# A change to a kernel

A Trainium2 kernel in raw Bass. Each change is traced through the code before it is run; then its result is given, and at the end why.

## The inputs

From the reference program:

~~~python
kernel_name = 'mk_perceiver_d2_seqx_r4_be23e5'
~~~

The reference program's inputs, by name, type and shape:

~~~text
x: float32 [32, 32, 256]
ctx_1024: float32 [32, 257, 256]
L0_xattn_w_q: float32 [256, 256]
L0_xattn_w_k: float32 [256, 256]
L0_xattn_w_v: float32 [256, 256]
L0_xattn_w_o: float32 [256, 256]
L0_xattn_b_o: float32 [256]
L0_attn_norm_w: float32 [256]
L0_attn_W_in: float32 [1024, 256]
L0_attn_conv_w: float32 [512, 1, 4]
L0_attn_conv_b: float32 [512]
L0_attn_W_x: float32 [192, 512]
L0_attn_W_dt: float32 [512, 64]
L0_attn_b_dt: float32 [512]
L0_attn_A_log: float32 [512, 64]
L0_attn_Dp: float32 [512]
L0_attn_W_out: float32 [256, 512]
L0_ffn_g1: float32 [256]
L0_ffn_g2: float32 [256]
L0_ffn_Wq: float32 [256, 256]
L0_ffn_Wkc: float32 [64, 256]
L0_ffn_Wvc: float32 [64, 256]
L0_ffn_Wo: float32 [256, 256]
L0_ffn_Wr: float32 [8, 256]
L0_ffn_expert_bias: float32 [8]
L0_ffn_sW1: float32 [256, 256]
L0_ffn_sW2: float32 [256, 256]
L0_ffn_sW3: float32 [256, 256]
L0_ffn_eW1: float32 [8, 256, 256]
L0_ffn_eW2: float32 [8, 256, 256]
L0_ffn_eW3: float32 [8, 256, 256]
L1_attn_Wq: float32 [256, 256]
L1_attn_Wk: float32 [256, 256]
L1_attn_Wv: float32 [256, 256]
L1_attn_conv_q: float32 [256, 4]
L1_attn_conv_k: float32 [256, 4]
L1_attn_conv_v: float32 [256, 4]
L1_attn_W_init: float32 [1, 16, 16, 16]
L1_attn_ln_gamma: float32 [16]
L1_attn_ln_beta: float32 [16]
L1_attn_Wg: float32 [256, 256]
L1_attn_Wo: float32 [256, 256]
L1_ffn_gate_w: float32 [256, 8]
L1_ffn_gate_b: float32 [8]
L1_ffn_w1: float32 [8, 256, 512]
L1_ffn_b1: float32 [8, 512]
L1_ffn_w2: float32 [8, 512, 256]
L1_ffn_b2: float32 [8, 256]
~~~

## The kernel

This version passes the check below. Parts that the changes do not touch are left out, as marked.

~~~python
from contextlib import ExitStack
import concourse.bass as bass
import numpy as np
from concourse import mybir
ALU = mybir.AluOpType
ACT = mybir.ActivationFunctionType
AX = mybir.AxisListType
F32 = mybir.dt.float32
BF16 = mybir.dt.bfloat16
U32 = mybir.dt.uint32
P = 128
B = 32
L = 32
T = B * L
D = 256
DC = D // P
HALF = 512
NH = T // HALF
TT = T // P
SK = 257
XH = 16
DK = D // XH
HPC = P // DK
DI = 512
IC = DI // P
NS = 64
# ... lines 27 to 30 left out
NORMS = [(0, "xn", 2), (1, "mn", 2), (1, "mr", 0), (2, "fn", 2), (2, "fr", 0), (2, "f2", 0), (3, "dn", 2),
         (4, "tn", 2), (5, "gn", 2)]
DENSE = [(0, "xq", 4, 0, 4), (0, "xw", 4, 0, 0), (1, "mi", 8, 0, 8), (1, "mo", 4, 0, 0),
# ... lines 34 to 41 stand in the diff
         + [(1, "once_3", "m_ea", 1), (1, "once_4", "m_eat", 1), (1, "once_5", "m_eaev", 1)]
         + [(stage, f"turn_{n}", name, events) for n, (name, events, later) in enumerate(TURNS)
            for stage, name, events in ((1, name, events), (4, later, 0))]
         + [(2, f"slot_wt{j}", f"fe_wt{j}", 32 * (E // 2 + j)) for j in range(2)]
         + [(3, f"slot_ctx{j}", f"d_ctx{j}", 16 * (TT // 2)) for j in range(2)]
         + [(3, "tile_qblk", "d_ms", TT), (3, "tile_norm", "d_tm", TT), (3, "tile_rec", "d_add", TT)]
         + [(3, "once_3", "d_m2", 1), (3, "once_4", "d_bb", 1), (3, "once_5", "d_tsq", 1)]
# ... lines 49 to 55 stand in the diff
        self.nc, self.ctx, self.made, self.base = nc, ctx, {}, {}
        self.count = {}
        for stage, n, means in NORMS:
            if stage >= first:
                for kind, events in (("in", 1), ("mean", means), ("xc", means), ("sq", NH), ("var", NH), ("sd", NH), ("rec", NH), ("bc", NH),
                                     ("out", NH if means else NH * DC)):
                    self.add(f"{n}_{kind}", f"norm_{kind}", events)
        for stage, n, groups, a, d in DENSE:
            if stage >= first:
                for kind, events in (("mm", groups), ("ev_a", a), ("ev_d", d)):
                    self.add(f"{n}_{kind}", f"dense_{kind}", events)
# ... lines 67 to 78 left out
    def at(self, name, n):
        return self[name], self.base.get(name, (name, 0))[1] + n
class Chain:
    def __init__(self, eng, sem):
        self.eng, self.sem, self.n = eng, sem, 0
    def link(self, ins):
        self.n += 1
        ins.then_inc(self.sem, 1)
        self.eng.wait_ge(self.sem, self.n)
# ... lines 88 to 92 left out
def build(nc, A, out, first=0, last=5):
    ctx = ExitStack()
    with ctx:
        S = Sems(nc, ctx, first)
        ar = ctx.enter_context(nc.sbuf_tensor("arena", [P, 51 * 1024], F32))
        ps = ctx.enter_context(nc.psum_tensor("ps", [P, 8, HALF], F32))
        dist = nc.dram_tensor("dist", (3, T, 87), F32, kind="Internal").ap()
        def view(off, *shape):
            n = int(np.prod(shape))
            v = ar[:, off:off + n]
            if len(shape) == 1:
                return v
            names = "abcd"[:len(shape)]
            return v.rearrange(f"p ({' '.join(names)}) -> p {' '.join(names)}", **dict(zip(names, shape)))
        def bview(off, *shape):
            n = int(np.prod(shape))
            v = ar[:, off:off + (n + 1) // 2].bitcast(BF16)
            if len(shape) == 1:
                return v
            names = "abcd"[:len(shape)]
            return v.rearrange(f"p ({' '.join(names)}) -> p {' '.join(names)}", **dict(zip(names, shape)))
        K = 1024
        xT = view(0, DC, T)
        CONST = 44 * K
        EXTRA = 46 * K + 64
        ident = view(CONST, P)
# ... lines 119 to 124 left out
        U = [view(2 * K * n, DC, T) for n in range(23)]
# ... lines 126 to 128 left out
        def load(sp, name, *pairs, shared=None):
            if shared:
                S.add(name, shared, 16 * len(pairs))
            for dst, src in pairs:
                sp.dma_start(dst, src).then_inc(S[name], 16)
            dma_n[name] = 16 * len(pairs)
        def half(v, c, h):
            return v[:, c, h * HALF:(h + 1) * HALF]
# ... lines 137 to 148 left out
        def norm_pe(pe, name, src, sq, rms=False):
# ... lines 150 to 169 left out
        def norm_act(act, name, src, sq, eps_n, rms=False):
            for h in range(NH):
# ... lines 172 to 175 left out
                nc.scalar.activation(sq[:, :, h * HALF:(h + 1) * HALF], src[:, :, h * HALF:(h + 1) * HALF],
                                     ACT.Square).then_inc(S[f"{name}_sq"], 1)
            for h in range(NH):
                act.wait_ge(*S.at(f"{name}_var", h + 1))
                nc.scalar.activation(n_sd[:, 4 * h:4 * h + 4], ps[:, h, 4 * h:4 * h + 4], ACT.Sqrt,
                                     bias=eps[:, eps_n:eps_n + 1]).then_inc(S[f"{name}_sd"], 1)
        def norm_dve(ch, name, src, xc, dst, rms=False, gain=None):
            dve = ch.eng
            if not rms:
                for h in range(NH):
                    dve.wait_ge(*S.at(f"{name}_mean", h + 1))
                    sl = slice(h * HALF, (h + 1) * HALF)
                    nc.vector.tensor_tensor(xc[:, :, sl], src[:, :, sl],
                                            ps[:, h:h + 1, :].broadcast_to([P, DC, HALF]),
                                            ALU.subtract).then_inc(S[f"{name}_xc"], 1)
# ... lines 191 to 332 left out
        def x_act(act):
            act.wait_ge(*S.at("ld_const", dma_n["ld_const"]))
            norm_act(act, "xn", Xn, Xo, 0)
            def keys(b, j):
                act.wait_ge(*S.at("x_k", b + 1))
                nc.scalar.copy(x0["kT"][j], ps[:, 4:6, 0:SK]).then_inc(S["x_kev"], 1)
            def exps(b, j):
                act.wait_ge(*S.at("x_max", b + 1))
                for g in range(4):
                    nc.scalar.activation(x0["p"][j][:, g, :], ps[:, g, 0:SK], ACT.Exp,
                                         bias=x0["st"][j][:, 0, g:g + 1],
                                         accum_out=x0["st"][j][:, 1, g:g + 1]).then_inc(S["x_exp"], 1)
            def turned(b):
                act.wait_ge(*S.at("x_pt", 2 * b + 1))
                act.wait_ge(*S.at("x_or", b + 1))
                nc.scalar.copy(x0["pT"][:, 0, :], ps[:, 4, :]).then_inc(S["x_pt0ev"], 1)
# ... lines 349 to 362 left out
        def x_dve(ch):
# ... lines 364 to 419 left out
            for g in range(4):
                nc.vector.tensor_tensor(x0["spread"][:, g], x0["plast"][:, g, :].unsqueeze(2).broadcast_to([P, B, L]),
                                        x0["own"].unsqueeze(1).broadcast_to([P, B, L]), ALU.mult).then_inc(S["x_spread"], 1)
# ... lines 423 to 465 left out
            normed(B - 1, 1)
        m_xm = view(6 * K, IC, T)
        m_z = view(10 * K, IC, T)
# ... lines 469 to 475 stand in the diff
        m_wdt = view(23 * K + 512, DI)
        m_win = view(42 * K, DC, 2 * DI)
        SM = CONST + 512
        m_wout = view(SM, IC, D)
        m_a = view(SM + 1024, IC, NS)
        m_cw = view(SM + 1280, IC, KW)
        m_cb1, m_dp, m_nw = (view(SM + 1296 + 4 * n, IC) for n in range(3))
        m_diag = view(EXTRA, IC, KW, P)
        SEQS = 2
        PAIRS = B // SEQS
        GROUPS = 4
        GP = PAIRS // GROUPS
        TAIL = EXTRA + 2048
        m_C = view(TAIL, PAIRS * L * SEQS + 32)
        m_EA = view(TAIL + 1056, DI)
# ... lines 491 to 501 stand in the diff
        m_row = view(34 * K, 2, CH, DI)
        m_h = view(6 * K, 2, 2, 2, DI)
        m_xa = view(26 * K, 2, 2, 2, DI)
        YS = 16
        m_ys = view(30 * K, 2, DI)
        m_yt = view(18 * K, TT, DI)
        m_yg = view(22 * K, IC, T)
        STEPS = GROUPS * L
        SHARE = 256
# ... lines 511 to 515 left out
        m_pos = {x: k for k, x in enumerate(m_order)}
        m_used = {x: k + 1 for k, x in enumerate(x for x in m_order if x[0] != "l")}
        m_turn = {x[1]: k for k, x in enumerate(x for x in m_order if x[0] == "r")}
        m_rows = nc.dram_tensor("m_rows", (2, B, L, DI), F32, kind="Internal").ap()
        m_bd = nc.dram_tensor("m_bd", (B, L, NS), F32, kind="Internal").ap()
# ... lines 521 to 526 stand in the diff
            load(sp, "ld_m0", (m_cw, A["L0_attn_conv_w"]))
            load(sp, "ld_m", (m_cb1, A["L0_attn_conv_b"]), (m_dp, A["L0_attn_Dp"]),
                 (m_a, A["L0_attn_A_log"]), (m_wx, A["L0_attn_W_x"]), (m_wdt[0:64], A["L0_attn_W_dt"]),
                 (m_wout, A["L0_attn_W_out"]))
            with nc.allow_non_contiguous_dma(reason="the bias as one row"):
                load(sp, "ld_mb", (m_wdt[64:65].rearrange("p (c q) -> p c q", c=IC),
                                   A["L0_attn_b_dt"].rearrange("q c -> c q").unsqueeze(0)))
            def keep_b(h):
                sp.wait_ge(*S.at("m_bev", h + 1))
                sp.dma_start(m_bd[16 * h:16 * h + 16].rearrange("(q s) t n -> (s t) q n", s=4),
                             m_Btok[:, 4 * h:4 * h + 4]).then_inc(S[f"m_st{h}"], 16)
            def keep_row(ty, q):
                if ty == 0 and q % 2:
# ... lines 540 to 548 stand in the diff
                    sp.wait_ge(*S.at("m_blk0", 2))
                if c >= 2:
                    sp.wait_ge(*S.at("m_fill", m_pos["d1", CH * (c - 2) + CH - 1] + 1))
                for s in range(SEQS):
                    for ty in range(2):
                        src = m_rows[ty, 8 * g:8 * g + 8, CH * k:CH * k + CH].rearrange("(j s) t d -> s j (t d)", s=SEQS)[s]
                        sp.dma_start(strided(m_row[:, buf].rearrange("p t d -> p (t d)"), 2 * ty + s),
                                     src).then_inc(S[f"m_row{buf}"], 16)
                    src = m_bd[8 * g:8 * g + 8, CH * k:CH * k + CH].rearrange("(j s) t n -> s j t n", s=SEQS)[s]
                    dst = strided(m_blk[:, buf, :, s, :], 2 + s)
                    sp.dma_start(dst, src).then_inc(S[f"m_blk{buf + 1}"], 16)
# ... lines 560 to 595 left out
        def bank_of(h, i):
            return 4 * h + (i + 3) % 4
        def m_pe(pe):
# ... lines 599 to 602 left out
            dense_pe(pe, "mi", [(P, [(m_win[:, k, m * P:(m + 1) * P], half(U[2], k, h)) for k in range(DC)])
                                for h in range(NH) for m in range(IC)], "d" * 8, list(range(8)))
            def product(bank, rows, pairs, done):
                for k, (lhsT, rhs) in enumerate(pairs):
# ... lines 607 to 669 stand in the diff
            pe.wait_ge(*S.at("m_selok", 1))
            def room(x):
                k = m_pos[x]
                if k >= 3:
                    gone = m_order[k - 3]
                    if gone[0] == "l":
                        pe.wait_ge(*S.at("m_lus", m_turn[gone[1]] + 1))
# ... lines 677 to 679 left out
            def spread(bank, weights, n, u, start=True):
                for jj in range(2):
                    r = slice(32 * (2 * u + jj), 32 * (2 * u + jj) + 32)
                    mm = nc.tensor.matmul(ps[:, bank + jj, :], weights[r], m_row[r, n // CH % 2, n % CH, :],
                                          start=start, stop=True)
                mm.then_inc(S["m_fill"], 1)
            sel = m_sel.rearrange("p s n -> p (s n)")
            def rates(n):
                arrived(n)
# ... lines 689 to 697 stand in the diff
                spread(room((f"d{u}", n)), m_blk[:, n // CH % 2, n % CH].rearrange("p s n -> p (s n)"), n, u)
            came = set()
            def arrived(n):
# ... lines 701 to 739 left out
            for h in range(NH):
                pe.wait_ge(*S.at("m_gate", 2 * h + 2))
                for m in range(DC):
                    product(2 * h + m, P, [(m_wout[:, k, m * P:(m + 1) * P], half(m_yg, k, h)) for k in range(IC)],
                            "mo_mm")
        def m_act(act):
            act.wait_ge(*S.at("ld_m0", dma_n["ld_m0"]))
            for c in range(IC):
                for j in range(KW):
                    nc.scalar.activation(m_diag[:, c, j, :], ident, ACT.Copy,
                                         scale=m_cw[:, c, j:j + 1]).then_inc(S["m_taps"], 1)
            norm_act(act, "mn", U[1], U[2], 0)
            act.wait_ge(*S.at("mn_out", 2))
# ... lines 753 to 777 stand in the diff
                    nc.scalar.activation(m_delta[:, q, :], ps[:, bank_of(h, i), :], ACT.Relu).then_inc(S["md_ev"], 1)
# ... lines 779 to 797 stand in the diff
                nc.scalar.activation(m_xa[:, 0, n % 2], m_xa[:, 0, n % 2], ACT.Exp, scale=-1.0).then_inc(S["m_dec"], 1)
            def decay_log(n):
                act.wait_ge(*S.at("m_fill", m_pos["l", n] + 1))
                if n >= 2:
                    act.wait_ge(*S.at("m_use", m_used["d1", n - 2]))
                bank = ring(m_pos["l", n])
                nc.scalar.activation(m_xa[:, 1, n % 2], ps[:, bank:bank + 2, :], ACT.Exp).then_inc(S["m_lus"], 1)
                act.wait_ge(*S.at("m_lus", m_turn[n] + 1))
                nc.scalar.activation(m_xa[:, 1, n % 2], m_xa[:, 1, n % 2], ACT.Exp, scale=-1.0).then_inc(S["m_dec"], 1)
            def keep(v):
# ... lines 808 to 810 left out
                nc.scalar.copy(m_ys[:, v % 2], ps[:, 6 + v % 2, :]).then_inc(S["m_yev"], 1)
            decay(1)
            decay_log(1)
            for n in range(STEPS):
                if rated(n + 2):
                    decay(n + 2)
                    decay_log(n + 2)
# ... lines 818 to 825 stand in the diff
            signal("mr_in")
            dve.wait_ge(*S.at("ld_m1", dma_n["ld_m1"]))
            norm_dve(ch, "mr", None, U[1], U[2], rms=True, gain=m_nw)
            signal("m_xused")
            for g in range(8):
                dve.wait_ge(*S.at("mi_mm", g + 1))
                nc.vector.tensor_copy(half(m_xm, g % IC, g // IC), ps[:, g, :]).then_inc(S["mi_ev_d"], 1)
            two = view(CONST + 1856, SEQS)
            ch.link(nc.vector.tensor_reduce(two, ident.rearrange("p (j r) -> p r j", r=32)[:, 0:SEQS, :], AX.X, ALU.add))
            for z in range(SEQS):
# ... lines 836 to 854 stand in the diff
            def rate(n):
                bank = ring(m_pos["r", n])
                dve.wait_ge(*S.at("m_fill", m_pos["r", n] + 1))
                if n >= 2:
                    dve.wait_ge(*S.at("m_use", m_used["d0", n - 2]))
                nc.vector.tensor_tensor(m_xa[:, 0, n % 2], m_EA.unsqueeze(1).broadcast_to([P, 2, DI]),
                                        ps[:, bank:bank + 2, :], ALU.mult).then_inc(S["m_use"], 1)
            def carry(n):
                own = slice(2 * DI - SHARE, 2 * DI)
                dve.wait_ge(*S.at("m_dec", 2 * m_turn[n] + 1))
                dve.wait_ge(*S.at("m_use", m_used["d0", n - 1]))
                x = flat(m_xa[:, 0, n % 2])[:, own]
                ch.link(nc.vector.tensor_tensor(x, x, flat(m_h[:, 0, (n - 1) % 2])[:, own], ALU.mult))
            def state(n, u):
                x = f"d{u}", n
                bank = ring(m_pos[x])
# ... lines 871 to 873 left out
                if n % L == 0:
                    nc.vector.tensor_copy(m_h[:, u, n % 2], ps[:, bank:bank + 2, :]).then_inc(S["m_use"], 1)
# ... lines 876 to 879 left out
            dve.wait_ge(*S.at("m_eaev", 1))
# ... lines 881 to 888 left out
            for h in range(NH):
                for c in range(IC):
                    dve.wait_ge(*S.at("m_yT", IC * h + c + 1))
                    nc.vector.scalar_tensor_tensor(out=half(m_yg, c, h), in0=half(m_u, c, h),
# ... lines 893 to 895 left out
            for g in range(4):
                m, h = g % 2, g // 2
                dve.wait_ge(*S.at("mo_mm", g + 1))
# ... lines 899 to 904 stand in the diff
            nc.gpsimd.tensor_tensor(xT, xT, U[1], ALU.add).then_inc(S["m_res"], 1)
            nc.gpsimd.memset(m_row.rearrange("p b t d -> p (b t d)"), 0.0).then_inc(S["m_blk0"], 1)
            pool.wait_ge(*S.at("mr_out", 4))
# ... lines 908 to 914 stand in the diff
                                            ALU.add).then_inc(S["m_delta"], 1)
            def carry(n, u):
                own = slice(0, 2 * DI if u else 2 * DI - SHARE)
                pool.wait_ge(*S.at("m_dec", 2 * m_turn[n] + u + 1))
                pool.wait_ge(*S.at("m_use", m_used[f"d{u}", n - 1]))
                x = m_xa[:, u, n % 2].rearrange("p j d -> p (j d)")[:, own]
                nc.gpsimd.tensor_tensor(x, x, m_h[:, u, (n - 1) % 2].rearrange("p j d -> p (j d)")[:, own],
# ... lines 922 to 926 left out
            def both(v, cp, h):
                return v[:, 2 * cp:2 * cp + 2, h * HALF:(h + 1) * HALF]
            for h in range(NH):
                pool.wait_ge(*S.at("my_ev", IC * (h + 1)))
                for cp in range(2):
                    nc.gpsimd.tensor_tensor(both(m_yg, cp, h), both(m_yg, cp, h), both(m_z, cp, h),
                                            ALU.mult).then_inc(S["m_gate"], 1)
# ... lines 934 to 957 left out
        def route_dve(ch, n, R, renorm):
# ... lines 959 to 966 left out
            v.tensor_tensor(R["lg"], R["lg"], over_e(R["s"][:, 0, :]), ALU.subtract).then_inc(S[n + "_sub"], 1)
# ... lines 968 to 978 left out
            if renorm:
                v.tensor_tensor(R["s"][:, 1, :], R["m8"][:, :, 1], R["m8"][:, :, 0], ALU.subtract).then_inc(S[n + "_d"], 1)
# ... lines 981 to 1051 left out
        def f_pe(pe):
# ... lines 1053 to 1104 left out
            def up(v, h, j, e):
                for f in range(2):
                    for part in range(2):
                        if not isinstance(v, int) or v or f:
                            pe.wait_ge(*S.at(("fe_sa", "fe_sb")[part], 2 * v + f))
# ... lines 1110 to 1143 left out
        def f_act(act):
# ... lines 1145 to 1151 left out
            for t in range(TT + 1):
                if t < TT:
                    act.wait_ge(*S.at("f_max", t + 1))
                    for hd in range(4):
                        nc.scalar.activation(f_S[t % 2][:, hd, :], f_S[t % 2][:, hd, :], ACT.Exp,
                                             bias=f_st[t % 2][:, 0, hd:hd + 1],
                                             accum_out=f_st[t % 2][:, 1, hd:hd + 1]).then_inc(S["f_exp"], 1)
                if t >= 1:
# ... lines 1160 to 1162 left out
                    nc.scalar.copy(f_pT[(t - 1) % 2], ps[:, 4 + (t - 1) % 2, :]).then_inc(S["f_ptev"], 1)
# ... lines 1164 to 1166 left out
            def gate(r, f):
# ... lines 1168 to 1170 left out
                nc.scalar.activation(f_sa[:, f, :], ps[:, 4, :], ACT.Silu).then_inc(S["fe_sa"], 1)
# ... lines 1172 to 1176 left out
        def f_dve(ch):
# ... lines 1178 to 1216 left out
            def product(v, r, h, f, e):
                dve.wait_ge(*S.at("fe_sa", r + 1))
                dve.wait_ge(*S.at("fe_ab", 2 * r + 2))
                nc.vector.tensor_tensor(f_sb, f_sa[:, f, :], ps[:, 5, :], ALU.mult).then_inc(S["fe_sb"], 1)
                dve.wait_ge(*S.at("fe_sb", r + 1))
                if not isinstance(v, int) or v >= 2:
                    dve.wait_ge(*S.at("fe_w2", v - 1))
                if e:
                    dve.wait_ge(*S.at("fe_c", v - 1))
                    ins = nc.vector.tensor_tensor(f_h[h][:, f, :], f_sb, ps[:, 6 + h, :], ALU.mult)
                else:
                    ins = nc.vector.tensor_copy(f_h[h][:, f, :], f_sb)
                ins.then_inc(S["fe_h"], 1)
                dve.wait_ge(*S.at("fe_h", r + 1))
# ... lines 1231 to 1263 left out
        WW = W + 1
        SLOTS = L + SEG - 1
# ... lines 1266 to 1277 left out
        d_least = view(12776, SLOTS, WW)
# ... lines 1279 to 1310 left out
        def d_pe(pe):
            norm_pe(pe, "dn", xT, U[2])
            def tile(g):
# ... lines 1314 to 1319 left out
                for k in range(DC):
                    for bi in range(SL):
                        own = slice(bi * SK, (bi + 1) * SK)
# ... lines 1323 to 1325 left out
                for k in range(DC):
                    for bi in range(SL):
                        own = slice(bi * SK, (bi + 1) * SK)
# ... lines 1329 to 1343 left out
            for n in range(SLOTS):
# ... lines 1345 to 1352 left out
                nc.tensor.transpose(ps[0:W, e % 4, :].bitcast(BF16)[:, o * PB:o * PB + PB],
                                    d_V[0:PB, s, 1:WW], identb[0:PB, 0:PB]).then_inc(S["d_vT"], 1)
            def turn(g):
# ... lines 1356 to 1360 left out
                mm.then_inc(S["d_tr"], 1)
# ... lines 1362 to 1379 left out
        def d_act(act):
            def squares(g):
                nc.scalar.activation(d_sq[g], d_ctx[g], ACT.Square).then_inc(S["d_sq"], 1)
            def centred(h):
                act.wait_ge(*S.at("dn_xc", h + 1))
                nc.scalar.activation(U[2][:, :, h * HALF:(h + 1) * HALF], U[1][:, :, h * HALF:(h + 1) * HALF],
                                     ACT.Square).then_inc(S["dn_sq"], 1)
            def deviation(h):
                act.wait_ge(*S.at("dn_var", h + 1))
                nc.scalar.activation(n_sd[:, 4 * h:4 * h + 4], ps[:, h, 4 * h:4 * h + 4], ACT.Sqrt,
                                     bias=eps[:, 0:1]).then_inc(S["dn_sd"], 1)
# ... lines 1391 to 1405 left out
            nc.scalar.activation(U[2], U[1], ACT.Square).then_inc(S["d_tsq"], 1)
# ... lines 1407 to 1411 left out
            for s in range(SLOTS):
                act.wait_ge(*S.at("d_fwd", max(3 * s, 1)))
                nc.scalar.copy(d_least[lane(1), s, 0:1], d_R[lane(0), s, W:WW]).then_inc(S["d_least"], 1)
            def turned(first, n):
                lo, (e, _) = SLOTS - first - n, turned_to(first)
                act.wait_ge(*S.at("d_vT", first + n))
# ... lines 1418 to 1420 left out
            for n in range(SLOTS - 1):
                act.wait_ge(*S.at("d_v", n + 1))
                for k in range(SEG - 1):
                    nc.scalar.copy(d_E[lane(k), 0:1], d_V[lane(k + 1), SLOTS - 1 - n, W:WW]).then_inc(S["d_choice"], 1)
# ... lines 1425 to 1427 left out
            for g in range(TT):
                act.wait_ge(*S.at("d_exp", g + 1))
                if g >= 2:
                    act.wait_ge(*S.at("d_tr", g - 1))
                nc.scalar.copy(d_tm[g % 2], ps[:, 4 + g % 2, 0:D]).then_inc(S["d_tm"], 1)
# ... lines 1433 to 1436 left out
        def d_dve(ch):
# ... lines 1438 to 1447 left out
            for g in range(TT):
                dve.wait_ge(*S.at("d_ab", g + 1))
                own = d_bb[:, g:g + 1]
# ... lines 1451 to 1473 left out
            for s in range(SLOTS):
                prev = R[:, s]
                nc.vector.tensor_tensor(least[:, s, 1:WW], prev[:, 1:WW], prev[:, 0:W], ALU.min).then_inc(S["d_fwd"], 1)
                nc.vector.tensor_copy(d_least[lane(2), s, 0:1], d_R[lane(1), s, W:WW]).then_inc(S["d_fwd"], 1)
                dve.wait_ge(*S.at("d_fwd", 3 * s + 2))
                dve.wait_ge(*S.at("d_least", s + 1))
# ... lines 1480 to 1482 left out
            own = slice(1, WW)
# ... lines 1484 to 1495 left out
            for n in range(SLOTS):
                s = SLOTS - 1 - n
                if n:
                    dve.wait_ge(*S.at("d_choice", 2 * n))
# ... lines 1500 to 1504 left out
                nc.vector.tensor_tensor(VD, V_[:, s].unsqueeze(1).broadcast_to([PB, 2, WW]),
                                        d_F[0:PB, 0:2, 2 + s * WW:2 + s * WW + WW], ALU.mult).then_inc(S["d_bw"], 1)
                dve.wait_ge(*S.at("d_bw", 2 * n + 1))
                nc.vector.tensor_tensor(E_[:, 1:WW], VD[:, 0, 1:WW], VD[:, 1, 0:W], ALU.add).then_inc(S["d_bw"], 1)
                dve.wait_ge(*S.at("d_bw", 2 * n + 2))
            for g in range(TT):
                dve.wait_ge(*S.at("d_tr", g + 1))
# ... lines 1512 to 1524 left out
        t_sq = [U[9], U[10]]
# ... lines 1526 to 1528 left out
        t_qm = [view(26 * K + 2048 * j, DC, HPC, P) for j in range(2)]
# ... lines 1530 to 1544 left out
        def t_pe(pe):
# ... lines 1546 to 1551 left out
            for n in range(4):
                pe.wait_ge(*S.at("t_sq", n + 1))
# ... lines 1554 to 1620 left out
        def t_act(act):
# ... lines 1622 to 1647 left out
            def squares(h):
                act.wait_ge(*S.at("t_cen", h + 1))
                own = slice(TT // NH * h, TT // NH * (h + 1))
                nc.scalar.activation(t_osq[:, own, :], t_o[:, own, :], ACT.Square).then_inc(S["t_osq"], 1)
            def deviation(h):
                act.wait_ge(*S.at("t_var", h + 1))
                nc.scalar.activation(t_st[:, 1, h * TG:(h + 1) * TG], t_st[:, 0, h * TG:(h + 1) * TG], ACT.Sqrt,
                                     bias=eps[:, 0:1], scale=1.0 / DK).then_inc(S["t_sd"], 1)
# ... lines 1656 to 1663 left out
        def t_dve(ch):
# ... lines 1665 to 1668 left out
            for n in range(6):
# ... lines 1670 to 1675 left out
                for s in range(1, KW):
                    ins = v.scalar_tensor_tensor(out=y3[:, :, s:], in0=x3[:, :, :L - s],
# ... lines 1678 to 1689 left out
                v.tensor_tensor(x, x, ps[:, g % 4, :], ALU.mult).then_inc(S["t_qk"], 1)
# ... lines 1691 to 1712 left out
                v.tensor_reduce(stat(0, h), heads(t_osq, h), AX.X, ALU.add).then_inc(S["t_var"], 1)
# ... lines 1714 to 1823 left out
        def g_act(act):
            norm_act(act, "gn", U[1], U[2], 0)
            route_act(act, "gr", f_R, False)
            def relu(r, f, j):
# ... lines 1828 to 1830 left out
                nc.scalar.activation(g_sa[:, f % 2, :], ps[:, 4 + f % 2, :], ACT.Relu,
                                     bias=g_b1[j][:, f:f + 1]).then_inc(S["ge_sa"], 1)
            def first(h):
                for f in range(FC):
                    act.wait_ge(*S.at("ge_a", FC * h + f + 1))
                    nc.scalar.activation(g_h[h][:, f, :], ps[:, 4 + f % 2, :], ACT.Relu,
                                         bias=g_b1[0][:, f:f + 1]).then_inc(S["ge_sa"], 1)
# ... lines 1838 to 1850 left out
        def g_dve(ch):
# ... lines 1852 to 1858 left out
            def product(v, h):
                dve.wait_ge(*S.at("ge_c", v + 1))
                if not isinstance(v, int) or v >= 2:
                    dve.wait_ge(*S.at("ge_w2", v - 1))
                for f in range(FC):
                    dve.wait_ge(*S.at("ge_sa", 4 * v + f + 1))
                    nc.vector.tensor_tensor(g_h[h][:, f, :], g_sa[:, f % 2, :], ps[:, 6 + h, :],
                                            ALU.mult).then_inc(S["ge_h"], 1)
# ... lines 1867 to 1889 left out
        def _(sp):
# ... lines 1891 to 1897 left out
        def _(dve):
# ... lines 1899 to 1906 left out
        def _(act):
# ... lines 1908 to 1910 left out
        def _(pool):
# ... lines 1912 to 1914 left out
        def _(pe):
# ... lines 1916 to 1923 left out
def constants():
    def split(v):
        parts = []
        for _ in range(3):
# ... lines 1928 to 2021 left out
~~~

## The check

Each version is built for the chip and then run in the instruction-level simulator with its race detector on. The run must end, and the outputs must be finite and agree with the reference within bounds. A version can fail by a data race, a semaphore race, a deadlock, NaN or inf, wrong values, a read of memory that it has not written, or a refusal by the build. The simulator fills memory that was never written with NaN and refuses most reads of bytes that still belong to an earlier tile.

## Change 1, to the kernel above

~~~diff
--- before.py
+++ after.py
@@ -34,8 +34,8 @@
          (2, "fq", 6, 0, 6), (2, "fw", 4, 0, 0), (4, "tp", 16, 16, 0), (4, "to", 4, 0, 0)]
 TURNS = [("m_fill", 504, "t_cen"), ("m_use", 380, "t_conv"), ("m_y", 128, "t_gate"), ("m_yev", 8, "t_mask"),
          ("m_dec", 248, "t_nrm"), ("m_kept", 248, "t_oev"), ("m_delta", 8, "t_om"), ("m_dudone", 8, "t_osq"),
-         ("m_dtev", 2, "t_qk"), ("m_cev", 4, "t_qm"), ("m_bev", 2, "t_rn"), ("m_dtmm", 2, "t_s"), ("m_cmm", 2, "t_sd"),
-         ("m_bmm", 2, "t_silu"), ("m_log", 2, "t_sq"), ("m_e", 2, "t_var"), ("m_gate", 4, "t_vev")]
+         ("m_dtev", 4, "t_qk"), ("m_cev", 4, "t_qm"), ("m_bev", 2, "t_rn"), ("m_dtmm", 2, "t_s"), ("m_cmm", 2, "t_sd"),
+         ("m_bmm", 2, "t_silu"), ("m_quad", 10, "t_sq"), ("m_e", 2, "t_var"), ("m_gate", 4, "t_vev")]
 SHARED = ([(0, f"slot_ctx{j}", f"x_ctx{j}", 16 * (B // 2)) for j in range(2)]
          + [(0, "tile_qblk", "x_qblk", DC * B), (0, "tile_norm", "x_norm", B), (0, "tile_rec", "x_rec", B)]
          + [(0, "once_1", "x_vl", 1), (0, "once_2", "x_vlast", 1)]
@@ -49,7 +49,7 @@
          + [(4, "once_1", "t_ss", 1), (4, "once_2", "t_root", 1), (4, "once_3", "t_oT", NH), (4, "once_4", "t_ln", NH)]
          + [(5, f"slot_wt{j}", f"ge_wt{j}", 48 * (E // 2)) for j in range(2)]
          + [(stage, f"both_{n}", name, events) for n, (name, events, later) in enumerate(
-             (("m_lus", 124, "d_vT"), ("m_ln", 4, "d_choice"), ("m_alt", 1, "d_bw"), ("m_alev", 1, "d_least")))
+             (("m_lus", 124, "d_vT"), ("m_sqd", 10, "d_tr"), ("m_ln", 4, "d_choice"), ("m_alt", 1, "d_bw"), ("m_alev", 1, "d_least")))
             for stage, name, events in ((1, name, events), (3, later, 0))])
 class Sems:
     def __init__(self, nc, ctx, first):
@@ -469,7 +469,6 @@
         m_u = view(14 * K, IC, T)
         m_dt = view(24 * K, T)
         m_delta = view(18 * K, TT, DI)
-        m_du = view(22 * K, TT, DI)
         m_e = view(26 * K, TT, DI)
         m_p = view(30 * K, TT, DI)
         m_wx = view(22 * K, IC, 5 * 64)
@@ -491,11 +490,17 @@
         m_sel = view(TAIL + 1568, SEQS, NS)
         m_a2 = view(TAIL + 1696, IC, SEQS, NS)
         m_Btok = view(TAIL + 2208, TT, NS)
-        m_id2 = view(TAIL + 2720, SEQS, NS)
+        m_id2 = bview(TAIL + 2720, SEQS, NS)
         m_tiny = view(TAIL + 2848, 1)
         m_back = view(TAIL + 2849, P // 16, 16)
-        m_al = view(EXTRA, DI)
+        m_al = [bview(TAIL + 1696, DI), bview(TAIL + 1952, DI), bview(SM + 1024, DI)]
+        m_left = view(TAIL + 2208, DI)
+        m_bias = view(TAIL + 2977, 5)
+        m_Bc = view(25 * K, T)
+        m_du = [view(EXTRA, 4, DI)[:, q] for q in range(4)] + [view(24 * K, 4, DI)[:, q] for q in range(4)]
         FRONT = 30
+        def m_sq(h, k):
+            return view((6 if h else 10) * K + 2048 * (k % 2), 4, DI)
         CH = 8
         NCH = L // CH
         m_blk = view(2 * K, 2, CH, SEQS, NS)
@@ -521,6 +526,10 @@
         m_yd = nc.dram_tensor("m_yd", (B, L // 16, 16, DI), F32, kind="Internal").ap()
         def strided(v, r):
             return v[r:P:32]
+        LOG1P_SCALE = 0.00203021383 ** 0.1
+        LOG1P = [(-re * LOG1P_SCALE, (im * LOG1P_SCALE) ** 2) for re, im in (
+            (2.3041420588, 0.5214615327), (1.7060648596, 1.3893640062), (0.7111556945, 1.7900149820),
+            (-0.3419611065, 1.5858499846), (-1.0774359515, 0.8404294442))]
         def m_load(sp):
             sp.wait_ge(*S.at("mn_in", 1))
             load(sp, "ld_m1", (m_nw[:, 0:DC], A["L0_attn_norm_w"]), (m_win, A["L0_attn_W_in"]))
@@ -540,9 +549,9 @@
                     sp.wait_ge(*S.at("m_ln", q // 2 + 1))
                 else:
                     sp.wait_ge(*S.at(("m_delta", "m_dudone")[ty], q + 1))
-                src = m_du if ty else m_p if q % 2 else m_delta
+                src = m_du[q] if ty else (m_p if q % 2 else m_delta)[:, q, :]
                 sp.dma_start(m_rows[ty, 4 * q:4 * q + 4].rearrange("s t d -> (s t) d"),
-                             src[:, q, :]).then_inc(S[f"m_st{q // 4}"], 16)
+                             src).then_inc(S[f"m_st{q // 4}"], 16)
             def chunk(c):
                 g, k, buf = c // NCH, c % NCH, c % 2
                 if c == 0:
@@ -607,63 +616,83 @@
                     mm = nc.tensor.matmul(ps[0:rows, bank, :], lhsT, rhs, start=(k == 0), stop=(k == len(pairs) - 1))
                 mm.then_inc(S[done], 1)
             pe.wait_ge(*S.at("m_taps", IC * KW))
-            for h in range(NH):
+            def conv(h):
                 for c in range(IC):
                     g = IC * h + c
                     pe.wait_ge(*S.at("mi_ev_d", g + 1))
+                    if g == 6:
+                        pe.wait_ge(*S.at("m_eaev", 1))
+                    if g == 7:
+                        pe.wait_ge(*S.at("m_alev", 1))
                     x3 = half(m_xm, c, h).rearrange("p (b t) -> p b t", t=L)
                     y3 = ps[:, g, :].rearrange("p (b t) -> p b t", t=L)
                     for s in range(KW):
                         mm = nc.tensor.matmul(y3[:, :, s:], m_diag[:, c, KW - 1 - s, :], x3[:, :, :L - s],
                                               start=(s == 0), stop=(s == KW - 1), skip_group_check=True)
                     mm.then_inc(S["mc_mm"], 1)
+            def steps_and_b(h):
                 pe.wait_ge(*S.at("ld_m", dma_n["ld_m"]))
                 pe.wait_ge(*S.at("mc_ev_a", IC * h + IC))
-                product(IC * h, 64, [(m_wx[:, k, 0:64], half(m_u, k, h)) for k in range(IC)], "m_dtmm")
-                product(IC * h + 1, P, [(m_wx[:, k, 192:320], half(m_u, k, h)) for k in range(IC)], "m_cmm")
+                product(IC * h, P, [(m_wx[:, k, 0:P], half(m_u, k, h)) for k in range(IC)], "m_dtmm")
+            def spread_c(h, bank):
+                product(bank, P, [(m_wx[:, k, 192:320], half(m_u, k, h)) for k in range(IC)], "m_cmm")
+            def step_sizes(h):
+                pe.wait_ge(*S.at("m_dtev", 2 * h + 1))
+                pe.wait_ge(*S.at("ld_mb", 16))
+                pe.wait_ge(*S.at("m_zero", 8))
                 for i in range(4):
                     q = 4 * h + i
-                    for k in range(IC):
-                        mm = nc.tensor.matmul(ps[:, IC * h + 2, i * NS:(i + 1) * NS], m_u[:, k, q * P:(q + 1) * P],
-                                              m_wx[:, k, 64:128], start=(k == 0), stop=(k == IC - 1))
-                mm.then_inc(S["m_bmm"], 1)
-                pe.wait_ge(*S.at("m_dtev", h + 1))
-                pe.wait_ge(*S.at("ld_mb", 16))
-                pe.wait_ge(*S.at("m_zero", 3))
-                for i in range(4):
-                    q = 4 * h + i
-                    if i == 2:
-                        pe.wait_ge(*S.at("m_cev", 2 * h + 2))
-                    if i == 3:
-                        pe.wait_ge(*S.at("m_bev", h + 1))
+                    if i == 1:
+                        pe.wait_ge(*S.at("m_dtev", 2 * h + 2))
                     nc.tensor.matmul(ps[:, bank_of(h, i), :], m_dt[0:65, q * P:(q + 1) * P], m_wdt[0:65],
                                      start=True, stop=True).then_inc(S["md_mm"], 1)
-            for h in range(NH):
+            def u_by_token(h):
                 for i in range(4):
                     q = 4 * h + i
                     pe.wait_ge(*S.at("md_ev", 2 * q + 2))
                     for c in range(IC):
                         mm = nc.tensor.transpose(ps[:, bank_of(h, i), c * P:(c + 1) * P], m_u[:, c, q * P:(q + 1) * P], ident)
                     mm.then_inc(S["mu_mm"], 1)
-            for h in range(NH):
-                for i in range(4):
-                    if h == 0:
-                        pe.wait_ge(*S.at("m_dudone", i + 1))
-                    else:
-                        pe.wait_ge(*S.at("mz_ev", i + 1))
-                    product(bank_of(0, i), P, [(m_win[:, k, (IC + i) * P:(IC + i + 1) * P], half(U[2], k, h))
-                                               for k in range(DC)], "mz_mm")
+            conv(0)
+            steps_and_b(0)
             pe.wait_ge(*S.at("m_ea", 1))
-            pe.wait_ge(*S.at("mz_ev", 5))
+            pe.wait_ge(*S.at("mi_ev_d", 8))
             for c in range(IC):
-                mm = nc.tensor.transpose(ps[:, 3, c * P:(c + 1) * P], m_a2[:, c].rearrange("p s n -> p (s n)"), ident)
+                mm = nc.tensor.transpose(ps[:, 6, c * P:(c + 1) * P], m_a2[:, c].rearrange("p s n -> p (s n)"), ident)
             mm.then_inc(S["m_eat"], 1)
-            pe.wait_ge(*S.at("mz_ev", 8))
             for c in range(IC):
                 for jj in range(2):
-                    mm = nc.tensor.matmul(ps[NS * jj:NS * jj + NS, 2, c * P:(c + 1) * P], m_a[:, c, :], ident,
+                    mm = nc.tensor.matmul(ps[NS * jj:NS * jj + NS, 7, c * P:(c + 1) * P], m_a[:, c, :], ident,
                                           start=True, stop=True)
             mm.then_inc(S["m_alt"], 1)
+            step_sizes(0)
+            conv(1)
+            u_by_token(0)
+            steps_and_b(1)
+            step_sizes(1)
+            for h in range(NH):
+                pe.wait_ge(*S.at("m_dudone", h + 1))
+                spread_c(h, bank_of(0, h))
+            pe.wait_ge(*S.at("m_dudone", 3))
+            pe.wait_ge(*S.at("m_dtev", 4))
+            for h in range(NH):
+                for q in range(4 * h, 4 * h + 4):
+                    mm = nc.tensor.transpose(ps[:, bank_of(0, 2), q * NS:(q + 1) * NS], m_Bc[NS:P, q * P:(q + 1) * P],
+                                             ident[NS:P, NS:P])
+                mm.then_inc(S["m_bmm"], 1)
+            u_by_token(1)
+            for n in range(8):
+                if n == 0:
+                    pe.wait_ge(*S.at("m_dudone", 4))
+                elif n < 3:
+                    pe.wait_ge(*S.at("m_cev", 2 * n))
+                elif n == 3:
+                    pe.wait_ge(*S.at("m_bev", 2))
+                else:
+                    pe.wait_ge(*S.at("mz_ev", n - 3))
+                product(bank_of(0, (n + 3) % 4), P, [(m_win[:, k, (IC + n % 4) * P:(IC + n % 4 + 1) * P], half(U[2], k, n // 4))
+                                                     for k in range(DC)], "mz_mm")
+            pe.wait_ge(*S.at("mz_ev", 8))
             pe.wait_ge(*S.at("m_dudone", TT))
             pe.wait_ge(*S.at("m_eaev", 1))
             pe.wait_ge(*S.at("m_alev", 1))
@@ -689,9 +718,11 @@
                 spread(room(("r", n)), sel, n, 0)
             def logs(n):
                 bank = room(("l", n))
-                for jj in range(2):
-                    r = slice(NS * jj, NS * jj + NS)
-                    nc.tensor.matmul(ps[:, bank + jj, :], m_id2[r].rearrange("p s n -> p (s n)"), m_al[r], start=True, stop=False)
+                for part in range(3):
+                    for jj in range(2):
+                        r = slice(NS * jj, NS * jj + NS)
+                        nc.tensor.matmul(ps[:, bank + jj, :], m_id2[r].rearrange("p s n -> p (s n)"), m_al[part][r],
+                                         start=(part == 0), stop=False)
                 spread(bank, sel, n, 1, start=False)
             def drive(n, u):
                 arrived(n)
@@ -753,25 +784,17 @@
             norm_act(act, "mr", U[1], U[2], 1, rms=True)
             act.wait_ge(*S.at("ld_m", dma_n["ld_m"]))
             nc.scalar.activation(m_a2, m_a.unsqueeze(2).broadcast_to([P, IC, SEQS, NS]), ACT.Exp).then_inc(S["m_ea"], 1)
-            act.wait_ge(*S.at("m_zero", 3))
-            for h in range(NH):
-                for c in range(IC):
-                    g = IC * h + c
-                    act.wait_ge(*S.at("mc_mm", g + 1))
-                    nc.scalar.activation(half(m_u, c, h), ps[:, g, :], ACT.Silu,
-                                         bias=m_cb1[:, c:c + 1]).then_inc(S["mc_ev_a"], 1)
+            def convolved(h, c):
+                g = IC * h + c
+                act.wait_ge(*S.at("mc_mm", g + 1))
+                nc.scalar.activation(half(m_u, c, h), ps[:, g, :], ACT.Silu,
+                                     bias=m_cb1[:, c:c + 1]).then_inc(S["mc_ev_a"], 1)
+            def steps_and_b(h):
+                own = slice(h * HALF, (h + 1) * HALF)
                 act.wait_ge(*S.at("m_dtmm", h + 1))
-                nc.scalar.copy(m_dt[0:64, h * HALF:(h + 1) * HALF], ps[0:64, IC * h, :]).then_inc(S["m_dtev"], 1)
-                act.wait_ge(*S.at("m_cmm", h + 1))
-                per = PAIRS // NH
-                for s in range(SEQS):
-                    r = slice(NS * s, NS * s + NS)
-                    nc.scalar.copy(m_C[r, FRONT + h * per * L * SEQS:FRONT + (h + 1) * per * L * SEQS]
-                                   .rearrange("p (j t s) -> p j t s", t=L, s=SEQS)[:, :, :, s],
-                                   ps[r, IC * h + 1, :].rearrange("p (j s t) -> p j s t", s=SEQS, t=L)[:, :, s, :]).then_inc(S["m_cev"], 1)
-                act.wait_ge(*S.at("m_bmm", h + 1))
-                nc.scalar.copy(m_Btok[:, 4 * h:4 * h + 4].rearrange("p q n -> p (q n)"),
-                               ps[:, IC * h + 2, 0:4 * NS]).then_inc(S["m_bev"], 1)
+                nc.scalar.copy(m_dt[0:64, own], ps[0:64, IC * h, :]).then_inc(S["m_dtev"], 1)
+                nc.scalar.copy(m_Bc[NS:P, own], ps[NS:P, IC * h, :]).then_inc(S["m_dtev"], 1)
+            def parts(h):
                 for i in range(4):
                     q = 4 * h + i
                     act.wait_ge(*S.at("md_mm", q + 1))
@@ -779,19 +802,60 @@
                     nc.scalar.activation(m_e[:, q, :], ps[:, bank_of(h, i), :], ACT.Abs).then_inc(S["md_ev"], 1)
                 act.wait_ge(*S.at("md_ev", 8 * h + 8))
                 nc.scalar.activation(m_e[:, 4 * h:4 * h + 4], m_e[:, 4 * h:4 * h + 4], ACT.Exp, scale=-1.0).then_inc(S["m_e"], 1)
+                act.wait_ge(*S.at("m_e", h + 1))
+            def square(h, k):
+                if k >= 2:
+                    act.wait_ge(*S.at("m_quad", 5 * h + k - 1))
+                nc.scalar.activation(m_sq(h, k), m_e[:, 4 * h:4 * h + 4], ACT.Square, scale=LOG1P_SCALE,
+                                     bias=m_bias[:, k:k + 1]).then_inc(S["m_sqd"], 1)
+            def spread_c(h):
+                act.wait_ge(*S.at("m_cmm", h + 1))
+                per = PAIRS // NH
+                for s in range(SEQS):
+                    r = slice(NS * s, NS * s + NS)
+                    nc.scalar.copy(m_C[r, FRONT + h * per * L * SEQS:FRONT + (h + 1) * per * L * SEQS]
+                                   .rearrange("p (j t s) -> p j t s", t=L, s=SEQS)[:, :, :, s],
+                                   ps[r, bank_of(0, h), :].rearrange("p (j s t) -> p j s t", s=SEQS, t=L)[:, :, s, :]).then_inc(S["m_cev"], 1)
+            def b_by_token(h):
+                act.wait_ge(*S.at("m_bmm", h + 1))
+                nc.scalar.copy(m_Btok[:, 4 * h:4 * h + 4].rearrange("p q n -> p (q n)"),
+                               ps[:, bank_of(0, 2), 4 * h * NS:4 * (h + 1) * NS]).then_inc(S["m_bev"], 1)
             def logged(h):
                 for q in (4 * h + 1, 4 * h + 3):
                     act.wait_ge(*S.at("m_delta", q + 1))
                     nc.scalar.activation(m_p[:, q, :], m_delta[:, q, :], ACT.Ln, bias=m_tiny[:, 0:1]).then_inc(S["m_ln"], 1)
+            act.wait_ge(*S.at("m_zero", 8))
+            for c in range(IC):
+                convolved(0, c)
+            steps_and_b(0)
+            act.wait_ge(*S.at("m_eat", 1))
+            nc.scalar.copy(m_EA, ps[:, 6, :]).then_inc(S["m_eaev"], 1)
+            parts(0)
+            square(0, 0)
+            square(0, 1)
+            convolved(1, 0)
+            square(0, 2)
+            for c in range(1, IC):
+                convolved(1, c)
+            square(0, 3)
+            square(0, 4)
+            steps_and_b(1)
+            parts(1)
+            square(1, 0)
+            square(1, 1)
+            spread_c(0)
+            square(1, 2)
+            spread_c(1)
+            act.wait_ge(*S.at("m_alev", 1))
+            b_by_token(0)
+            b_by_token(1)
+            square(1, 3)
+            square(1, 4)
             logged(0)
             for h in range(NH):
                 for i in range(4):
                     act.wait_ge(*S.at("mz_mm", 4 * h + i + 1))
-                    nc.scalar.activation(half(m_z, i, h), ps[:, bank_of(0, i), :], ACT.Silu).then_inc(S["mz_ev"], 1)
-            act.wait_ge(*S.at("m_eat", 1))
-            nc.scalar.copy(m_EA, ps[:, 3, :]).then_inc(S["m_eaev"], 1)
-            act.wait_ge(*S.at("m_alt", 1))
-            nc.scalar.copy(m_al, ps[:, 2, :]).then_inc(S["m_alev"], 1)
+                    nc.scalar.activation(half(m_z, i, h), ps[:, bank_of(0, (i + 3) % 4), :], ACT.Silu).then_inc(S["mz_ev"], 1)
             logged(1)
             def decay(n):
                 act.wait_ge(*S.at("m_use", m_used["r", n]))
@@ -818,8 +882,6 @@
                 if n % YS == 1 and n > YS:
                     keep(n // YS - 1)
             keep(2 * GROUPS - 1)
-        LOG1P = (1.0, -0.49999982118, 0.33332559466, -0.24987269938, 0.19890744985, -0.16105680168,
-                 0.12418411672, -0.08244141191, 0.04147793353, -0.01340739243, 0.00203021383)
         def m_dve(ch):
             dve = ch.eng
             norm_dve(ch, "mn", xT, U[1], U[1])
@@ -836,19 +898,25 @@
                 ch.step(nc.vector.tensor_tensor(m_id2[:, z], ident[:, 0:NS], ident[:, NS:P], ALU.add))
             ch.link(nc.vector.tensor_copy(m_back, ident.rearrange("p (a b) -> p a b", b=16)[:, :, ::-1]))
             nc.vector.tensor_copy(m_sel, two.unsqueeze(2).broadcast_to([P, SEQS, NS])).then_inc(S["m_selok"], 1)
+            dve.wait_ge(*S.at("m_alt", 1))
+            ch.link(nc.vector.tensor_copy(m_al[0], ps[:, 7, :]))
+            ch.link(nc.vector.tensor_tensor(m_left, ps[:, 7, :], m_al[0], ALU.subtract))
+            ch.link(nc.vector.tensor_copy(m_al[1], m_left))
+            ch.link(nc.vector.tensor_tensor(m_left, m_left, m_al[1], ALU.subtract))
+            nc.vector.tensor_copy(m_al[2], m_left).then_inc(S["m_alev"], 1)
             for h in range(NH):
                 e, p = (v[:, 4 * h:4 * h + 4] for v in (m_e, m_p))
                 dve.wait_ge(*S.at("m_e", h + 1))
-                ch.link(nc.vector.tensor_scalar(p, e, LOG1P[-1], None, ALU.mult))
-                for k in range(len(LOG1P) - 2, 0, -1):
-                    ch.link(nc.vector.scalar_tensor_tensor(out=p, in0=p, scalar=LOG1P[k], in1=e,
-                                                           op0=ALU.add, op1=ALU.mult))
-                nc.vector.scalar_tensor_tensor(out=p, in0=p, scalar=LOG1P[0], in1=e,
-                                               op0=ALU.add, op1=ALU.mult).then_inc(S["m_log"], 1)
+                for k, (_, left) in enumerate(LOG1P):
+                    n = 5 * h + k + 1
+                    dve.wait_ge(*S.at("m_sqd", n))
+                    nc.vector.scalar_tensor_tensor(out=p, in0=m_sq(h, k), scalar=left, in1=p if k else e,
+                                                   op0=ALU.add, op1=ALU.mult).then_inc(S["m_quad"], 1)
+                    dve.wait_ge(*S.at("m_quad", n))
                 for q in range(4 * h, 4 * h + 4):
                     dve.wait_ge(*S.at("m_delta", q + 1))
                     dve.wait_ge(*S.at("mu_mm", q + 1))
-                    nc.vector.tensor_tensor(m_du[:, q, :], m_delta[:, q, :], ps[:, bank_of(h, q % 4), :],
+                    nc.vector.tensor_tensor(m_du[q], m_delta[:, q, :], ps[:, bank_of(h, q % 4), :],
                                             ALU.mult).then_inc(S["m_dudone"], 1)
             def flat(v):
                 return v.rearrange("p j d -> p (j d)")
@@ -899,6 +967,8 @@
                 ch.link(nc.vector.tensor_tensor(half(xT, m, h), half(xT, m, h), ps[:, g, :], ALU.add))
         def m_pool(pool):
             nc.gpsimd.memset(m_tiny, 1e-37).then_inc(S["m_zero"], 1)
+            for k, (bias, _) in enumerate(LOG1P):
+                nc.gpsimd.memset(m_bias[:, k:k + 1], bias).then_inc(S["m_zero"], 1)
             nc.gpsimd.memset(m_C, 0.0).then_inc(S["m_zero"], 1)
             nc.gpsimd.memset(m_dt, 1.0).then_inc(S["m_zero"], 1)
             pool.wait_ge(*S.at("mn_out", 2))
@@ -908,7 +978,7 @@
             pool.wait_ge(*S.at("m_res", 1))
             nc.gpsimd.memset(m_blk.rearrange("p b t s n -> p (b t s n)"), 0.0).then_inc(S["m_blk0"], 1)
             for h in range(NH):
-                pool.wait_ge(*S.at("m_log", h + 1))
+                pool.wait_ge(*S.at("m_quad", 5 * h + 5))
                 pool.wait_ge(*S.at("md_ev", 8 * h + 8))
                 for q in range(4 * h, 4 * h + 4):
                     nc.gpsimd.tensor_tensor(m_delta[:, q, :], m_delta[:, q, :], m_p[:, q, :],
~~~

### Trace

1. Hunks in order.
- TURNS: `m_dtev` 2→4; `m_log` replaced by `m_quad` (10).
- SHARED: `m_sqd` (10) paired with `d_tr`.
- Views: `m_du` becomes eight rows at EXTRA and 24K; `m_id2` bf16; `m_al` three bf16 parts; new `m_left`, `m_bias`, `m_Bc` (25K), `m_sq` (10K for h=0, 6K for h=1).
- LOG1P as five quadratic factors; `keep_row` indexes `m_du[q]`.
- `m_pe`: new order; dt and B in one product; A in banks 6, 7; C in banks 3, 0; B transposed into `bank_of(0, 2)`; z in rotated banks.
- `logs`: three bf16 matmuls per bank.
- `m_act`: new order with `square`, `spread_c`, `b_by_token`.
- `m_dve`: split of bank 7 into `m_al`; five `m_quad` steps per half.
- `m_pool`: five bias memsets; waits on `m_quad`.

2. Counts. `m_dtev`: two copies × 2 halves = 4. `m_sqd` and `m_quad`: 5 × 2 = 10 each. `m_cev` 4, `m_bev` 2, `m_bmm` 2, `m_cmm` 2 match the table. `m_zero`: 1 + 5 + 1 + 1 = 8, and both waits ask for 8, the full count. `m_sqd` takes the semaphore of `d_tr`; the body of `Sems.add` is left out.

3. Space. TAIL = 47104 + 64 + 2048 = 49216 words. `m_back` ends at TAIL + 2849 + 128 = TAIL + 2977, where `m_bias` starts. It ends at word 52198 = 208792 bytes, inside the arena's 52224 words = 208896 bytes. The arena is unchanged.

4. SBUF aliases. Is any old tenant still being read?
- `m_al[0]`, `m_al[1]` cover TAIL+1696..2208 = `m_a2`, read by the `m_eat` transposes. DVE waits for `m_alt` 1, issued later on PE. The Trainium skill, "TensorE: Matmul & The Clock Gate", states that matmuls finish in program order, so those reads are over.
- `m_al[2]` covers `m_a` (256 words). ACT's read is behind `m_ea` 1, which PE waits for; PE's reads end at `m_alt`.
- `m_left` = `m_Btok`: `act.wait_ge(*S.at("m_alev", 1))` stands before `b_by_token(0)`.
- `m_du[0..3]` = `m_diag` (EXTRA..TAIL): DVE waits for `mu_mm` q+1, which follows `conv(1)` on PE.
- `m_du[4..7]` = `m_dt` and `m_Bc` (24K..26K): `mu_mm` 5 follows `step_sizes(1)` and all B transposes.
- `m_sq(0, ·)` = `m_z`: ACT writes z after `square(1, 4)`, which waited for `m_quad` 8 ≥ 5.
- `m_sq(1, ·)` = `m_xm`: ACT has passed `mc_mm` 8. As `m_h` it is rewritten by DVE after its own wait on `m_quad` 10.
- Buffer reuse: k=2 waits for `m_quad` 5h+1 (reader of k=0), k=3 for 5h+2, k=4 for 5h+3.
Each alias has its wait.

5. First reads. `m_Bc[64:128]` is written for both halves by `steps_and_b`; PE waits for `m_dtev` 4. `m_bias` is covered by `m_zero` 8. `parts` ends with a wait on `m_e`, so `square` reads the finished Exp. `m_al` is read after PE's wait on `m_alev`, `m_id2` after `m_selok`. Nothing unwritten is read.

6. PSUM, first part. `bank_of(0, i)` = 3, 0, 1, 2; `bank_of(1, i)` = 7, 4, 5, 6.
- `steps_and_b(0)` writes bank 0 after `mc_ev_a` 4.
- Banks 6, 7 are written after `mi_ev_d` 8; ACT reads 6, DVE reads 7.
- `step_sizes(0)`: bank 0 at i=1 waits for `m_dtev` 2; banks 3, 1, 2 were freed by `mc_ev_a` 4.
- `conv(1)`: bank 6 waits for `m_eaev`, bank 7 for `m_alev`.
- `u_by_token` waits for `md_ev` 2q+2 per bank.
- `step_sizes(1)`: bank 4 waits for `m_dtev` 4.
- `spread_c`: bank 3 after `m_dudone` 1 (q=0), bank 0 after `m_dudone` 2 (q=1).
- z: `bank_of(0, (n + 3) % 4)` = 2, 3, 0, 1, guarded by `m_dudone` 4, `m_cev` 2, `m_cev` 4, `m_bev` 2, then `mz_ev` n−3. ACT uses the same map.
All of these are ordered.

7. PSUM bank 1, the B transposes. After `m_dudone` 3, PE writes `ps[:, bank_of(0, 2), q * NS:(q + 1) * NS]`. For h=0, q=0..3 fill columns 0..255 and `m_bmm` becomes 1. For h=1, q=4..7 fill columns 256..511 with no wait between, and `m_bmm` becomes 2. Each output spans 128 partitions.
`b_by_token(0)` waits only for `S.at("m_bmm", h + 1)` = 1 and reads bank 1, columns 0..255, on all 128 partitions.
Does another wait of ACT already imply `m_bmm` 2? Its preceding waits are:
- `m_cmm` 2, issued on PE before the transposes;
- `m_alev` 1, far earlier;
- `m_quad` 6, behind which DVE had seen `mu_mm` 4, `m_delta` 4, `m_e` 2 and `m_sqd` 6; these reach back at most to `md_mm` 8, also before the transposes.
In the other direction, PE's first wait on `m_bev` comes at n=3 of the z loop, after the h=1 transposes.
The Trainium skill, "PSUM — Partial Sum Buffer", states that two engines on one bank and quadrant collide even at disjoint columns. The removed code gave each half its own bank, `IC * h + 2`, with one increment after the last write. Here ACT's read and PE's four h=1 writes to bank 1 are unordered: a bank conflict.

8. Progress. ACT `square(0, 2)` needs `m_quad` 1; DVE needs `m_alt`, `m_e` 1, `m_sqd` 1, all issued earlier. `m_dudone` 1..4 need Pool's `m_delta` (after `m_quad` 5, `md_ev` 8) and `mu_mm` 1..4, which precede PE's waits on `m_dudone`. `square(1, 2)` needs `m_quad` 6, reached after those. `m_dudone` 5..8 need `m_quad` 10, and `square(1, 3)`, `square(1, 4)` follow `m_bmm` 2, which needs only `m_dudone` 3 and `m_dtev` 4. No cycle appears; SP's issue order is left out.

9. Values. Each factor is s²((e − re)² + im²) with s¹⁰ = 0.00203. Sum of roots: 2 × 3.3019 = 6.604 = 0.013407 / 0.0020302. Product of |root|²: 5.581 × 4.841 × 3.710 × 2.632 × 1.867 ≈ 492.6, times 0.0020302 ≈ 1.0, the old constant term. Three bf16 parts carry about 24 bits of A, and `start=(part == 0)` opens each bank once. The numbers agree.

10. Operands. `m_id2` and `m_al` are both bf16, with fp32 PSUM output. Each DVE split reads at most one PSUM input. The transpose takes [64, 128] from partition 64 with `ident[NS:P, NS:P]` at the same start and writes [128, 64]; all eight use one row tile. Pool touches SBUF only.

11. Weighing. Counts, aliases, progress, values and operands close. One fault stands: `b_by_token(0)` against the h=1 transposes in bank 1, unordered on every schedule. The bytes are disjoint and ACT probably arrives late, so a pass is possible if only real overlap in time is reported. The forecast is a PSUM bank conflict reported as a data race.

Verdict before the run: it fails with a data race (chance of passing: 33 in 100).

### Result

The version failed with a data race.

~~~text
PsumBankConflict: PSUM bank conflict (core 0): Activation READ(ps) and the earlier PE WRITE(ps) both use PSUM bank 1, partitions 0-31, and nothing orders them: the earlier instruction is PE instruction #1496 and engine Activation is only synchronized with PE instructions through #1492.
Prior Instruction I-7156 :  PE Matmult out=[dt.float32@ps_set+960:[[4096, 128], [1, 64]]] in=[dt.float32@arena_set+3387456:[[52224, 64], [1, 64]], dt.float32@arena_set+3368832:[[52224, 64], [1, 128]]] start_tensor_calc=True stop_tensor_calc=True is_transpose=True tile_size=(64, 128) tile_position=(64, 0)  update:S[turn_13]++1
Current Instruction I-4158 : ACT TensorCopy wait:S[turn_13]>=1 out=[dt.float32@arena_set+51424:[[52224, 128], [1, 256]]] in=[dt.float32@ps_set+512:[[4096, 128], [1, 256]]]  update:S[turn_10]++1
~~~

## Trying a fix

Step 7 found this fault. `turn_13` is `m_bmm`; the ACT copy waits for 1 and reads bank 1 from element 512. PE #1496 is the q=7 transpose at 960 = 512 + 7 * 64, while count 1 covers PE only through #1492. Both copies must wait for `NH`.

~~~diff
--- before.py
+++ after.py
@@ -818,5 +818,5 @@
                                    ps[r, bank_of(0, h), :].rearrange("p (j s t) -> p j s t", s=SEQS, t=L)[:, :, s, :]).then_inc(S["m_cev"], 1)
             def b_by_token(h):
-                act.wait_ge(*S.at("m_bmm", h + 1))
+                act.wait_ge(*S.at("m_bmm", NH))
                 nc.scalar.copy(m_Btok[:, 4 * h:4 * h + 4].rearrange("p q n -> p (q n)"),
                                ps[:, bank_of(0, 2), 4 * h * NS:4 * (h + 1) * NS]).then_inc(S["m_bev"], 1)
~~~

Count 2 of `m_bmm` comes with the q=7 transpose, so both ACT copies follow all eight writes to bank 1, and `m_bev` 2 still guards the next write at n=3. PE reaches that count with `m_dudone` 3 and `m_dtev` 4, neither of which needs `b_by_token`, so no cycle arises. No total changes. The remaining risk is a second fault hidden behind this one, in an alias or a left-out line. Chance of passing: 83 in 100.

The patched version passed the check.

The run confirms that waiting for both `m_bmm` counts orders the pair, with no further fault in this check; the patched version was not run on a chip. The patch cures the fault and gives up the first copy's overlap with the h=1 transposes. "Both copies must wait for `NH`" is too strong: `b_by_token(1)` already waited for 2, and a PE wait on `m_bev` 1 before those transposes would also order the pair.

## Why change 1 failed

The deciding rule is in the Trainium skill, "PSUM — Partial Sum Buffer": two engines must not use one bank and quadrant at once, even at disjoint columns. Before the change each half had its own bank, `IC * h + 2`, so a wait for `h + 1` covered every B write to the bank read. By that page, overlapping accesses on a chip would raise `PSUM_COLLISION`, and the read would likely return wrong values (not run).

The trace in hindsight. The forecast of a bank conflict was right, and step 7 decided it. Step 4 holds for `m_h` too: it spans 8 × 512 = 4096 words from 6K, so the DVE rewrite covers both `m_sq(1, ·)` buffers, and the cited wait on `m_quad` 10 closes it. The result bears on step 11's doubt: the message gives the missing order, not an overlap in time, as its ground. Steps 2 and 8 rested on left-out lines (`Sems.add`, SP's order); the patched version's pass is consistent with both.

To carry over. When a change packs the outputs of two halves into one PSUM bank, check each PE write into that bank and quadrant against the reader, not only the write of the columns it reads: either the reader's wait covers that write, or PE waits for the read before it issues that write.
